# A change to a kernel

A Trainium2 kernel in raw Bass. Each change is traced through the code before it is run; then its result is given, and at the end why.

## The inputs

From the reference program:

~~~python
kernel_name = 'mk_gnn_preln_d1_gnn_r8_b86b4c'
_drawn_inputs = setup_inputs
def setup_inputs(seed: int=0):
    np.random.seed(seed)
    _w = jnp.asarray
    def _rec_inputs():
        import jax
        import jax.numpy as jnp
        _gk = jax.random.key(seed)
        x = -0.000202 + 1 * jax.random.normal(jax.random.fold_in(_gk, 1), (12500, 64), jnp.float32)
        src = jax.random.randint(jax.random.fold_in(_gk, 2), (400000,), 0, 12500, jnp.int32)
        dst = jax.random.randint(jax.random.fold_in(_gk, 3), (400000,), 0, 12500, jnp.int32)
        _o = jnp.argsort(dst, stable=True)
        src = src[_o]
        dst = dst[_o]
        return (x, src, dst)
    x, src, dst = _rec_inputs()
    def _L0_gnn_setup():
        import jax, jax.numpy as jnp
        import numpy as np
        N = 12500
        E = 150000
        D = 64
        L = 3
        key = jax.random.key(seed)
        ks = jax.random.split(key, 8)
        s = 1.0 / np.float32(np.sqrt(D))
        x = jax.random.normal(ks[0], (N, D), jnp.float32)
        edge_index = jax.random.randint(ks[1], (2, E), 0, N, dtype=jnp.int32)
        W1 = jax.random.normal(ks[2], (L, D, D), jnp.float32) * s
        b1 = jnp.zeros((L, D), jnp.float32)
        W2 = jax.random.normal(ks[3], (L, D, D), jnp.float32) * s
        b2 = jnp.zeros((L, D), jnp.float32)
        Wf = jax.random.normal(ks[4], (D, D), jnp.float32) * s
        bf = jnp.zeros((D,), jnp.float32)
        return {'x': x, 'edge_index': edge_index, 'W1': W1, 'b1': b1, 'W2': W2, 'b2': b2, 'Wf': Wf, 'bf': bf}
    _L0_gnn_all = _L0_gnn_setup()
    _L0_gnn_in = {k: v for k, v in _L0_gnn_all.items() if k in ('W1', 'b1', 'W2', 'b2', 'Wf', 'bf')}
    del _L0_gnn_all
    return {'x': x, 'src': src, 'dst': dst, 'L0_gnn_W1': _L0_gnn_in['W1'], 'L0_gnn_b1': _L0_gnn_in['b1'], 'L0_gnn_W2': _L0_gnn_in['W2'], 'L0_gnn_b2': _L0_gnn_in['b2'], 'L0_gnn_Wf': _L0_gnn_in['Wf'], 'L0_gnn_bf': _L0_gnn_in['bf']}
def setup_inputs(seed=0):
    import zlib
    import numpy as np
    out = dict(_drawn_inputs(seed))
    spreads = {'L0_gnn_b1': (0.0, 0.1), 'L0_gnn_b2': (0.0, 0.1), 'L0_gnn_bf': (0.0, 2.0)}
    factors = {'x': 119.276}
    for name, (base, spread) in spreads.items():
        noise = np.random.default_rng([zlib.crc32(name.encode()), seed]).standard_normal(out[name].shape)
        drawn = base * np.exp(spread * noise) if base else spread * noise
        out[name] = jnp.asarray(drawn.astype(out[name].dtype))
    for name, factor in factors.items():
        out[name] = (out[name] * factor).astype(out[name].dtype)
    return out
~~~

## The kernel

This version passes the check below. Parts that the changes do not touch are left out, as marked.

~~~python
from contextlib import ExitStack
import numpy as np
import concourse.bass as bass
from concourse import mybir
from concourse.alu_op_type import AluOpType as ALU
F32, F16, F8 = mybir.dt.float32, mybir.dt.float16, mybir.dt.float8e4
I32, U16, U8 = mybir.dt.int32, mybir.dt.uint16, mybir.dt.uint8
ACT = mybir.ActivationFunctionType
AX = mybir.AxisListType
ds = bass.ds
P = 128
N, D, L, E = 12500, 64, 3, 400000
KT = -(-N // P)
NP = KT * P
TAIL = N - (KT - 1) * P
HALF = NP // 2
HALF_T = KT // 2
REST = (N - (HALF_T - 1) * 2 * P) // 2
HROWS = 2
HI = 32
LP = 25
HBYTES = LP * HI * 4
ROWB = HROWS * HBYTES
WIN = 128
WT = NP // 2 // P
EVENS = -(-WT // 2)
def pair_at(place):
    return 2 * place if place < EVENS else 2 * (place - EVENS) + 1
GRAN = 16
EP = 125
EC = E // EP
FAN = EC // GRAN
LAST_START = (E - WIN) // GRAN
KG = 7
GROUPS = WT // KG
KINDS = 3
RK_UNIT = 16.0
COUNT_UNIT = 2.0 ** -9
WEIGHT_UNIT = 2.0 ** -6
NIBBLE = 16
BUILD = WT
HG = 4
SLOTS = 2
HW = P // HG
QN = 8
QW = P // QN
FEW = 4
FEW_FROM = 32
PITCH = 512 // 8
WORDS = 2 * 13
CPITCH = WORDS + 2
COLS = 2 * WORDS + 1
PSLOTS = 2
TURNED = 3
LAG = 2
WR = 6
NB = 448
SBB = 2
SBC = NB * SBB * 2
SBH = SBC // 2
SBT = SBC // P
SB = NP // SBC
CK = 7
CH = KT // CK
RING = 4
ROUND = 2
ROUNDS = CH // ROUND
UNITS = ROUNDS * SB
AHEAD = KG + 1
FUSED = BUILD - AHEAD
RING0 = 4
MB = 4
BLOCKS = -(-HALF_T // MB)
FINISH = [(0, 4), (4, 3)]
WIDE = 2
SLOT_LOADS = [len(range(s, CH, RING)) for s in range(RING)]
EARLY = {1: CH - 4, 2: CH - 2}
EARLY_PEAKS = {1: 2 * (SB - 2), 2: 2 * (SB - 1)}
SCALED = 2.0 ** 10
SCALED_LIMIT = 2.0 ** 15
EPS = 1e-5
LN_SUM_TO_MEAN = 1.0 / D
CONSTANTS = 12
CAST_AT = [0, 2]
X_PIECES = [(0, 3), (3, 4), (4, 7)]
def gnn_kernel(nc, x, src, dst, W1, b1, W2, b2, Wf, bf, out):
    ctx = ExitStack()
    with ctx:
        def sb(name, shape, dt):
            return ctx.enter_context(nc.sbuf_tensor(name, shape, dt))
        def sem(name):
            return ctx.enter_context(nc.semaphore(name))
        def scratch(name, shape, dt):
            return nc.dram_tensor(name, shape, dt, kind="Internal").ap()
# ... lines 95 to 108 left out
        W2b = sb("W2b", [P, L, P], F32)
# ... lines 110 to 113 left out
        message_bias = sb("message_bias", [P, L, D], F32)
# ... lines 115 to 117 left out
        ones = sb("ones", [P, P], F32)
# ... lines 119 to 127 left out
        peak = sb("peak", [P, BUILD], F32)
# ... lines 129 to 140 left out
        uS = sb("uS", [P, MB * P], F32)
        b1_next = sb("b1_next", [P, L], F32)
        bf_last = sb("bf_last", [P, D], F32)
        ARENA = 107008
        arena = sb("arena", [P, ARENA], U8)
        def view(at, shape, dt, rows=P):
            size = {F32: 4, I32: 4, F16: 2, U16: 2, U8: 1}[dt]
            n = size * int(np.prod(shape))
            assert at % 4 == 0 and at + n <= ARENA
            v = arena[0:rows, at:at + n].bitcast(dt)
            if len(shape) == 2:
                v = v.rearrange("p (a b) -> p a b", a=shape[0])
            if len(shape) == 3:
                v = v.rearrange("p (a b c) -> p a b c", a=shape[0], b=shape[1])
            return v, at + n
# ... lines 156 to 165 left out
        def by_units(a):
            return a.rearrange("p (c g) -> p c g", g=GRAN)
# ... lines 168 to 200 left out
        def ring(slot):
            return ring0[:, slot, :] if slot < RING0 else ring_last
        so_far = msg[:].rearrange("p k d -> p (k d)").rearrange("p (s b n) -> p s b n", s=SB, b=SBB)
        def kept_sums(st, b):
            return so_far[:, st, b, :]
# ... lines 206 to 226 left out
        ps = ctx.enter_context(nc.psum_tensor("ps", [P, 8, 512], F32))
# ... lines 228 to 250 left out
        def link(ins, eng):
            chain[0] += 1
            ins.then_inc(s["vector_chain"], 1)
            eng.wait_ge(s["vector_chain"], chain[0])
        passed = {e: sem(f"waits_passed_{e}") for e in ("sync", "scalar", "tensor", "gpsimd")}
        def wait_alone(eng, semaphore, value):
            eng.wait_ge(semaphore, value)
            if not isinstance(value, int):
                eng.sem_inc(passed[{"SP": "sync", "Activation": "scalar", "PE": "tensor", "Pool": "gpsimd"}[eng.engine.name]], 1)
        TILE_SIGNALS = {"tensor": [3] + [6] * (L - 1) + [4], "scalar": [2] + [4] * (L - 1) + [3],
                        "vector": [2] + [3] * (L - 1) + [3], "loaded": [16] + [32] * (L - 1) + [48],
                        "stored": [16] + [32] * (L - 1) + [16]}
        EDGE_CHUNKS = E // P
        BOTH = (slice(0, 2 * EVENS), slice(2 * EVENS, KT))
        WEIGHT_LOADS = 16
        def tiles_before(kind, l, t):
            each = TILE_SIGNALS[kind]
            return t * each[l + 1] + KT * sum(each[:l + 1])
        def general(eng, tile, edges):
            eng.wait_ge(s["verdict"], 1)
            fine = eng.value_load(good_i[0:1, 0:1], min_val=0, max_val=1)
            with eng.If(fine < 1):
                for l in range(-1, L):
                    if tile is not None:
                        with eng.Fori(0, KT - 1) as i:
                            tile(l, i)
                        tile(l, KT - 1)
                    if edges is not None and l < L - 1:
                        edges(l + 1)
        halves = msg[:].rearrange("p (k w) d -> p k w d", w=2)
        stacked_h0 = parts[:].rearrange("p k c -> p (k c)").bitcast(F32).rearrange("p (k w d) -> p k w d", w=2, d=D)
        key_bank = ps[:, 3, :].bitcast(F16)[:, 0:KINDS * P].rearrange("p (j c) -> p j c", j=KINDS)
        def product(quarter):
            bank = 4 + 2 * (quarter % PSLOTS)
            return ps[:, bank:bank + 2, :].rearrange("p two n -> p (two n)").rearrange("p (c n) -> p c n", n=PITCH)
        both_products = ps[:, 4:8, :].rearrange("p b n -> p (b n)").rearrange("p (q c n) -> p q c n", q=PSLOTS, n=PITCH)
        SCALE_AT = 2 * BLOCKS + 2
        FUSE_AT = SCALE_AT + 10
        def parts_at(k):
            n = k - SCALE_AT
            if n == 2:
                return (0, 1)
            return (n // 2,) if n % 2 == 0 and 2 <= n // 2 < CH else ()
        def unit_of(j):
            return j - AHEAD if j >= AHEAD else -1
        def half(n):
            return slice(n * D, (n + 1) * D)
        def exchanged(u, b):
            return b * (ROUNDS - 2 - min(u // SB, ROUNDS - 2)) % 2
        def swapped(l, b):
            return b * l % 2
        def chunks_before(g):
            return UNITS * ROUND + g * CH
        TAIL_UNITS = UNITS - FUSED
        def used_before(g):
            return TAIL_UNITS + g * (CH - 1)
        def fan(n):
            return ps[:, (n + 1) % 2 * 4:(n + 1) % 2 * 4 + 4, :].rearrange("p b n -> p (b n)").rearrange(
                "p (c n) -> p c n", n=256)[:, 0:KG, :]
        block = ctx.enter_context(nc.Block())
        @block.sync
        def _(sp):
            def edge_rows(a):
                return a.rearrange("(p c) -> p c", p=EP)
# ... lines 315 to 319 left out
            def pairs(a, odd):
                return a[0:whole, :].rearrange("(k two p w) d -> two p k (w d)", two=2, p=P, w=2)[odd]
            def last_pair(a):
                return a[whole:N, :].rearrange("(p w) d -> p (w d)", w=2)
# ... lines 324 to 335 left out
            def store_h0(odd):
                h0_rows = stacked_h0.rearrange("p k w d -> p k (w d)")
                sp.wait_ge(s["h0_made"], BLOCKS if odd else -(-EVENS // MB))
                if odd:
                    sp.dma_start(pairs(h0_dram, 1), h0_rows[:, EVENS:WT, :]).then_inc(s["h0_stored"], 16)
                else:
                    sp.dma_start(pairs(h0_dram, 0), h0_rows[:, 0:EVENS - 1, :]).then_inc(s["h0_stored"], 16)
                    sp.dma_start(h0_dram[whole:NP, :].rearrange("(p w) d -> p (w d)", w=2),
                                 h0_rows[:, EVENS - 1, :]).then_inc(s["h0_stored"], 16)
            def store_counts(k):
                sp.wait_ge(s["counts_turned"], k + 1)
                j, h = k // HG, k % HG
                for d in range(2):
                    for r in range(HROWS):
                        q = (d * HROWS + r) * HI
                        sp.dma_start(counts_dram[j * 2 + d, h * HW:(h + 1) * HW, r * HBYTES:(r + 1) * HBYTES],
                                     ctile[q:q + HI, k % TURNED, :]).then_inc(counts_stored[k % TURNED], 16)
            def load_round(n):
                u, c = n // ROUND, n % ROUND
                if c == 0 and u % SB == 0:
                    groups = HG * KG * (u // SB + 1)
                    for slot in range(TURNED):
                        sp.wait_ge(counts_stored[slot], 64 * len(range(slot, groups, TURNED)))
                if n >= RING0:
                    sp.wait_ge(s["counts_unpacked"], n - RING0 + 1)
                sp.dma_start(ring0[:, n % RING0, :].rearrange("p (k n) -> p k n", k=CK),
                             counts_rows[ROUND * (u // SB) + c][:, :, u % SB * SBH:(u % SB + 1) * SBH]).then_inc(
                    round_loaded[n % RING0], 16)
# ... lines 364 to 400 left out
            def stretch_rows(a, st, piece, mine):
                lo, hi = X_PIECES[piece]
                place = st * KG + lo
                mine = mine.rearrange("p (k w) d -> p k (w d)", w=2)
                if place <= EVENS - 1 < place + hi - lo:
                    assert hi - lo == 1
                    return last_pair(a), mine[0:REST, lo, :]
                odd = int(place >= EVENS)
                k = place - odd * EVENS
                return pairs(a, odd)[:, k:k + hi - lo, :], mine[:, lo:hi, :]
            def load_x(st):
                for piece in range(len(X_PIECES)):
                    frm, to = stretch_rows(x, st, piece, x_t)
                    sp.dma_start(to, frm).then_inc(s["x_again"], 16)
            def store_out(st):
                sp.wait_ge(s["out_made"], 2 * (st + 1))
                for piece in range(len(X_PIECES)):
                    to, frm = stretch_rows(out, st, piece, out_t)
                    sp.dma_start(to, frm).then_inc(s["out_stored"], 16)
# ... lines 420 to 449 left out
            def edges(l):
                sp.wait_ge(gs["stored"], tiles_before("stored", l, 0))
                sp.wait_ge(gs["zeros_made"], 1)
                sp.dma_start(agg_dram.rearrange("(k p) d -> p k d", p=P), msg[:]).then_inc(gs["agg_cleared"], 16)
                sp.wait_ge(gs["agg_cleared"], 16 * (l + 1))
                with sp.Fori(0, EDGE_CHUNKS) as c:
                    sp.dma_start(e_dst, dst[ds(c * P, P)].unsqueeze(1)).then_inc(es[l]["dst_loaded"], 16)
                    sp.dma_start(e_src, src[ds(c * P, P)].unsqueeze(1)).then_inc(es[l]["src_loaded"], 16)
                    wait_alone(sp, es[l]["added"], c * 16 + 16)
            general(sp, tile, edges)
        @block.gpsimd
        def _(pool):
            nc.gpsimd.memset(msg[:, 2 * EVENS - 2:2 * EVENS, :], 0.0).then_inc(s["x_padded"], 1)
            nc.gpsimd.memset(ones[:], 1.0).then_inc(s["constants_made"], 1)
            for blocks in (W1b, W2b, Wfb):
                nc.gpsimd.memset(blocks[:], 0.0).then_inc(s["blocks_cleared"], 1)
# ... lines 466 to 468 left out
            for a in (node_less, row_base):
                for to, count, base in ((a[:, 0:EVENS], EVENS, 0), (a[:, EVENS:WT], WT - EVENS, 2 * P)):
                    nc.gpsimd.iota(to, pattern=[[4 * P, count]], base=base, channel_multiplier=2,
                                   allow_small_or_imprecise_dtypes=True).then_inc(s["constants_made"], 1)
            nc.gpsimd.iota(row_iota[:], pattern=[[1, P]], base=0, channel_multiplier=0,
                           allow_small_or_imprecise_dtypes=True).then_inc(s["constants_made"], 1)
            nc.gpsimd.iota(word_iota[:], pattern=[[1, WORDS]], base=0, channel_multiplier=0,
                           allow_small_or_imprecise_dtypes=True).then_inc(s["constants_made"], 1)
            pool.wait_ge(s["constants_made"], 7)
            nc.gpsimd.tensor_scalar(node_less[:], node_less[:], 1.0, -0.5, ALU.mult, ALU.add).then_inc(s["constants_made"], 1)
# ... lines 479 to 488 left out
            def gather(t):
                if t % KG == 0 or t < WR:
                    pool.wait_ge(s["starts_found"], min(t // KG, 1) + 1)
                if t >= WR:
                    pool.wait_ge(s["keys_turned"], t - WR + 1)
                pool.indirect_dma_start(win[:, t % WR, :], None, edges_dram.rearrange("(r f) -> r f", f=2 * GRAN),
                                        bass.IndirectOffsetOnAxis(ap=start_i[:, t:t + 1], axis=0)).then_inc(
                    windows_gathered[t % WR], 16)
            def share_peak(l):
                pool.wait_ge(s["peak_made"], l + 1)
                nc.gpsimd.partition_all_reduce(scal[:, l, 1:2], scal[:, l, 0:1], P, bass.bass_isa.ReduceOp.max).then_inc(
                    s["peak_shared"], 1)
            def weigh(k):
                h = k % HG
                pairs = hot_c[:, k % SLOTS, :, 0:WORDS].bitcast(I32)
                pool.wait_ge(s["keys_kept"], k // 2 + 1)
                pool.wait_ge(s["cols_made"], k + 1)
                nc.gpsimd.tensor_tensor(pairs, pairs,
                                        weight_now[:, h * HW:(h + 1) * HW].unsqueeze(2).to_broadcast([P, HW, WORDS // 2]),
                                        ALU.mult).then_inc(s["hots_made"], 1)
# ... lines 509 to 519 left out
            def edges(l):
# ... lines 521 to 523 left out
                with pool.Fori(0, EDGE_CHUNKS) as c:
# ... lines 525 to 531 left out
                    pool.indirect_dma_start(agg_dram, bass.IndirectOffsetOnAxis(ap=e_to, axis=0), e_agg, None,
                                            bounds_check=NP - 1, oob_is_err=False).then_inc(es[l]["added"], 16)
            general(pool, None, edges)
        @block.vector
        def _(dve):
# ... lines 537 to 549 left out
            def node_steps(n):
                places = range(n * KG, (n + 1) * KG)
                for run in ([p for p in places if p < EVENS], [p for p in places if p >= EVENS]):
                    if run:
                        a, b = run[0], run[-1] + 1
                        last = v.tensor_scalar(step[0:EP, a * P:b * P], nodes[:, 0:(b - a) * P], float(2 * P * pair_at(a)), tops,
                                               ALU.add, ALU.is_gt)
                last.then_inc(s["steps_made"], 1)
# ... lines 558 to 575 left out
            def find_starts(groups):
                t = slice(groups.start * KG, groups.stop * KG)
                dve.wait_ge(s["fans_counted"], groups.stop)
                link(v.scalar_tensor_tensor(start_f[:, t], signs[:, t], 0.5, rows_before[:, t], ALU.mult, ALU.add), dve)
                link(v.tensor_scalar(start_f[:, t], start_f[:, t], FAN / 2 - FAN - 1.0, 0.0, ALU.add, ALU.max), dve)
                v.tensor_scalar(start_i[:, t], start_f[:, t], float(LAST_START), None, ALU.min).then_inc(s["starts_found"], 1)
            find_starts(range(0, 1))
            less, var, inv, tmp = (stat[:, j, :] for j in range(4))
# ... lines 584 to 604 left out
            def compare_keys(out, numbers, width, key):
                shape = [P, key.shape[1], width // 2, 2]
                return v.tensor_tensor(out, numbers.rearrange("p (m two) -> p m two", two=2).unsqueeze(1).to_broadcast(shape),
                                       key.unsqueeze(2).to_broadcast(shape), ALU.is_equal)
            def turn_counts(k):
                dve.wait_ge(s["batch_kept"], 2 * k + 2)
                if k >= TURNED:
                    dve.wait_ge(counts_stored[k % TURNED], 64 * (k // TURNED))
                v.transpose(ctile[:, k % TURNED, :].bitcast(I32), stage[:, k % 2, :].bitcast(I32)).then_inc(s["counts_turned"], 1)
            def make_hots(k):
                j, h, slot = k // HG, k % HG, k % SLOTS
                u, w = h // 2, slice(h % 2 * HW, (h % 2 + 1) * HW)
                if h % 2 == 0:
                    dve.wait_ge(s["keys_kept"], j * 2 + u + 1)
                if k >= SLOTS:
                    dve.wait_ge(s["batch_multiplied"], 2 * (k - SLOTS) + 2)
                words = hot_c[:, slot, :, 0:WORDS].rearrange("p c (m two) -> p c m two", two=2)
                compare_keys(words.bitcast(U16), word_iota[:], WORDS, key_now[:, u, 1, w, :]).then_inc(s["cols_made"], 1)
                few = FEW if k >= FEW_FROM else 0
                compare_keys(hot_r[:, slot, few:HW, :].rearrange("p c (m two) -> p c m two", two=2), row_iota[:], P,
                             key_now[:, u, 0, w.start + few:w.stop, :]).then_inc(s["rows_made"], 1)
            def keep_message(m):
                n = min(MB, HALF_T - m * MB)
                if m == 0:
                    dve.wait_ge(s["weights_fused"], 1)
                dve.wait_ge(s["message0_done"], m + 1)
                to = halves[:, m * MB:m * MB + n, :, :]
                v.tensor_tensor(to, ps[:, 2, 0:n * P].rearrange("p (k w d) -> p k w d", w=2, d=D),
                                message_bias[:, 0:1, :].unsqueeze(1).to_broadcast([P, n, 2, D]), ALU.add).then_inc(
                    s["message_kept"], 1)
                dve.wait_ge(s["message_kept"], m + 1)
                v.tensor_reduce(peak[:, m:m + 1], to, AX.XYZ, ALU.max, apply_absolute_value=True).then_inc(
                    s["peak_found"], 1)
            def unpack_low(n):
                dve.wait_ge(round_loaded[n % RING0], 16 * (n // RING0 + 1))
                u, c = n // ROUND, n % ROUND
                if u and c == 0:
                    dve.wait_ge(s["chunks_multiplied"], u)
                elif u:
                    dve.wait_ge(s["sums_done"], SBB * u)
                v.tensor_scalar(spread[:, n % WIDE, 0, :].bitcast(U16), ring0[:, n % RING0, :].bitcast(U16), 0x0F0F, None,
                                ALU.bitwise_and)
            def unpack_high(n):
                v.tensor_scalar(spread[:, n % WIDE, 1, :].bitcast(U16), ring0[:, n % RING0, :].bitcast(U16), 4, 0x0F0F,
                                ALU.logical_shift_right, ALU.bitwise_and).then_inc(s["counts_unpacked"], 1)
            def judge_piece(n):
                if n == 0:
                    dve.wait_ge(s["batch_kept"], BUILD * QN)
                rows = row_edges[:, n * BUILD * QN // KG:(n + 1) * BUILD * QN // KG, :]
                v.tensor_reduce(counted_edges[:, 0, n:n + 1], rows, AX.XY, ALU.add)
                last = v.tensor_reduce(counted_edges[:, 1, n:n + 1], rows, AX.XY, ALU.max)
                if n == KG - 1:
                    link(last, dve)
            def judge():
                v.tensor_reduce(good[:, 0:1], counted_edges[:, 0, :], AX.X, ALU.add)
                link(v.tensor_reduce(good[:, 1:2], counted_edges[:, 1, :], AX.X, ALU.max), dve)
                link(v.tensor_scalar(good[:, 1:2], good[:, 1:2], NIBBLE - 1.0, None, ALU.is_le), dve)
            def find_peak(l, found, peaks):
                dve.wait_ge(s["peak_found"], found)
                v.tensor_reduce(scal[:, l, 0:1], peak[:, 0:peaks], AX.X, ALU.max).then_inc(s["peak_made"], 1)
            def make_scale(l):
                c = [scal[:, l, j:j + 1] for j in range(8)]
                if l:
                    dve.wait_ge(s["peak_shared"], l)
                else:
                    dve.wait_ge(s["peak_spread"], 1)
                    c[1] = ps[:, 2, P:P + 1]
                link(v.tensor_scalar(c[2], c[1], 2.0 ** -100, None, ALU.max), dve)
                link(v.tensor_scalar(c[3].bitcast(I32), c[2].bitcast(I32), 0x7F800000, None, ALU.bitwise_and), dve)
                link(v.reciprocal(c[4], c[3]), dve)
                link(v.tensor_scalar(c[6], c[3], 1.0 / SCALED / COUNT_UNIT, None, ALU.mult), dve)
                v.tensor_scalar(c[5], c[4], SCALED, None, ALU.mult).then_inc(s["scale_made"], 1)
            def lower_parts(l, n):
                t = slice(n * CK, (n + 1) * CK)
                dve.wait_ge(s["scale_made"], l + 1)
                dve.wait_ge(s["upper_made"], l * CH + n + 1)
                v.scalar_tensor_tensor(parts[:, t, D:P], msg[:, t, :], scal[:, l, 5:6], parts[:, t, 0:D], ALU.mult,
                                       ALU.subtract).then_inc(s["parts_made"], 1)
            def check_scale(l):
                dve.wait_ge(s["peak_found"], BLOCKS + l * 2 * SB)
                link(v.tensor_reduce(fits[:, l, 0:1], peak[:, EARLY_PEAKS[l]:2 * SB], AX.X, ALU.max), dve)
                link(v.tensor_scalar(fits[:, l, 1:2], fits[:, l, 0:1], scal[:, l, 5:6], SCALED_LIMIT, ALU.mult, ALU.is_le), dve)
# ... lines 687 to 729 left out
            def add_own(i, b):
                dve.wait_ge(s["hidden0_kept"], BLOCKS)
                dve.wait_ge(s["sums_read"], i * 2 + b + 1)
                if i:
                    dve.wait_ge(s["own_done"], 2 * i)
                cols = slice(b * NB, (b + 1) * NB)
                v.tensor_tensor(U[:, cols], zP[:, cols], hT[:, i * SBH + b * NB:i * SBH + (b + 1) * NB], ALU.add).then_inc(
                    s["u_added"], 1)
            def finish(l, i, w):
# ... lines 739 to 741 left out
                if l < L - 1:
# ... lines 743 to 747 left out
                    v.tensor_reduce(peak[:, ds(i * 2 + w, 1)], to, AX.XYZ, ALU.max,
                                    apply_absolute_value=True).then_inc(s["peak_found"], 1)
                else:
                    to, old = (a.rearrange("p (k w) d -> p k w d", w=2)[:, first:first + n, :, :] for a in (out_t, x_t))
# ... lines 752 to 757 left out
                    dve.wait_ge(s["m_done"], g * 2 + 2)
                    v.tensor_tensor(to, to, bank, ALU.add).then_inc(s["out_made"], 1)
            def stretch(l, i, before, last=False):
                read_sums(*before)
                first = before[0] < l
# ... lines 763 to 792 left out
                if not (last and l == L - 1):
                    unpack(i, l, 0, 1)
                if last and l < L - 1:
                    lower_parts(l + 1, EARLY[l + 1] - 1)
            for k in range(BUILD * HG):
                j, h = k // HG, k % HG
                u = unit_of(j)
                make_hots(k)
                if k >= LAG:
                    turn_counts(k - LAG)
                if h == 0 and u >= 0:
                    unpack_high(ROUND * u)
                    unpack_low(ROUND * u + 1)
                if h == 1 and u >= 0:
                    unpack_high(ROUND * u + 1)
                if h == 3 and 0 <= unit_of(j + 1) < FUSED:
                    unpack_low(ROUND * unit_of(j + 1))
                if k >= 3 and k % 2 == 1 and k // 2 - 1 < BLOCKS:
                    keep_message(k // 2 - 1)
                if k == SCALE_AT - 1:
                    find_peak(0, BLOCKS, BLOCKS)
                if k == SCALE_AT:
                    dve.wait_ge(s["peak_turned"], 1)
                    v.tensor_reduce(scal[0:1, 0, 7:8], ps[0:1, 2, 0:P], AX.X, ALU.max).then_inc(s["peak_row"], 1)
                if k == SCALE_AT + 1:
                    make_scale(0)
                for n in parts_at(k - 2):
                    lower_parts(0, n)
                if k == FUSE_AT + 2:
                    dve.wait_ge(s["weights_fused"], 2)
                    v.tensor_tensor(bf_last[:], bfrow[:], ps[:, 2, 3 * P + L:3 * P + L + D], ALU.add).then_inc(
                        s["weights_fused"], 1)
            turn_counts(BUILD * HG - 2)
            unpack_tail(ROUND * FUSED)
            turn_counts(BUILD * HG - 1)
            unpack_tail(ROUND * FUSED + 1)
            unpack_tail(ROUND * FUSED + 2)
# ... lines 830 to 880 left out
            def edges(l):
                with dve.Fori(0, EDGE_CHUNKS) as c:
# ... lines 883 to 891 left out
                    dve.wait_ge(es[l]["vector"], c * 7 + 4)
                    v.tensor_reduce(e_seen, e_before, AX.X, ALU.add).then_inc(es[l]["vector"], 1)
                    dve.wait_ge(es[l]["vector"], c * 7 + 5)
                    v.scalar_tensor_tensor(e_to, e_seen, 65536.0, e_srcf, ALU.mult, ALU.add).then_inc(
# ... lines 896 to 901 left out
        def _(act):
# ... lines 903 to 911 left out
            for to, frm in weights:
                if to.ndim == 3 and to.shape[0] == P and frm.ndim == 2:
                    to = to.rearrange("p l d -> p (l d)")
                with nc.allow_non_contiguous_dma(reason="192 biases"):
                    act.dma_start(to, frm).then_inc(s["weights_loaded"], 16)
            act.wait_ge(s["constants_made"], CONSTANTS)
            def count_fans(n):
                t = slice(n * KG, (n + 1) * KG)
                act.wait_ge(s["fans_made"], n + 1)
                if n >= 2:
                    act.wait_ge(s["fans_counted"], n - 1)
                for k in range(KG):
                    a.activation(sign_out[:, n % 2, k, :], fan(n)[:, k, 0:FAN], ACT.Sign, scale=-1.0,
                                 bias=node_less[:, n * KG + k:n * KG + k + 1], accum_out=signs[:, n * KG + k:n * KG + k + 1])
                a.copy(rows_before[:, t], fan(n)[:, :, FAN]).then_inc(s["fans_counted"], 1)
            for n in range(GROUPS):
                count_fans(n)
                if n in CAST_AT:
                    half = CAST_AT.index(n)
                    c = slice(half * FAN // 2, (half + 1) * FAN // 2)
                    act.wait_ge(s["columns_cut"], half + 1)
                    a.copy(pk_column[:, c, :], by_units(e5)[:, c, :]).then_inc(s["columns_kept"], 1)
            def copy_weights():
                act.wait_ge(s["weights_loaded"], 16 * WEIGHT_LOADS)
                for l in range(L):
                    a.activation(b2_wide[:, l, :], ones[0:D, :], ACT.Copy, scale=b2s[0:D, l:l + 1])
                act.wait_ge(s["weights_turned"], 1)
                a.copy(turned, ps[:, 2, 0:L * P]).then_inc(s["weights_copied"], 1)
            def keep_message_weights():
                act.wait_ge(s["message_weights_made"], 1)
                a.copy(W2b[:], ps[:, 2, 0:L * P].rearrange("p (l c) -> p l c", l=L))
                a.copy(message_bias[:], ps[:, 1, 0:L * D].rearrange("p (l d) -> p l d", l=L)).then_inc(s["weights_fused"], 1)
            copy_weights()
            keep_message_weights()
            def make_h0(m):
                for k in range(2 * MB * m, min(2 * MB * (m + 1), KT)):
                    last = a.activation(stacked_h0[:, k // 2, k % 2, :], msg[:, k, :], ACT.Relu, scale=stat[:, 2, k:k + 1],
                                        bias=stat[:, 0, k:k + 1])
                last.then_inc(s["h0_made"], 1)
            def relate_rows(t):
                act.wait_ge(windows_gathered[t % WR], 16 * (t // WR + 1))
                if t:
                    act.wait_ge(s["keys_turned"], t)
                a.copy(keys_row[:].rearrange("p j (c g) -> p j c g", g=GRAN), win_keys[:, t % WR, :, :, :])
                a.activation(by_units(rk_now[:]), win_row[:, t % WR, :, :], ACT.Identity, scale=1.0 / RK_UNIT,
                             bias=row_base[:, t:t + 1]).then_inc(s["rows_relative"], 1)
            def keep_keys(t, u):
                if t:
                    act.wait_ge(s["rows_made"], (t - 1) * HG + 2 * u + 2)
                    act.wait_ge(s["hots_made"], (t - 1) * HG + 2 * u + 2)
                act.wait_ge(s["keys_turned"], t + 1)
                a.copy(key_now[:, u, :, :, :], key_bank[:, 0:2, u * P // 2:(u + 1) * P // 2].unsqueeze(3).to_broadcast(
                    [P, 2, P // 2, 2]))
                a.activation(few_now[:, 2 * u:2 * u + 2, :], key_bank[:, 0, u * P // 2:(u + 1) * P // 2].rearrange(
                    "p (h c) -> p h c", h=2)[:, :, 0:FEW], ACT.Copy, scale=-1.0)
                a.copy(weight_now[:, u * P // 2:(u + 1) * P // 2], key_bank[:, 2, u * P // 2:(u + 1) * P // 2]).then_inc(
                    s["keys_kept"], 1)
            relate_rows(0)
# ... lines 970 to 975 left out
            def keep_h0(m):
                n = min(MB, HALF_T - m * MB) * P
                act.wait_ge(s["h0_turned"], m + 1)
                a.copy(hT[:, m * MB * P:m * MB * P + n], ps[:, 1, 0:n]).then_inc(s["h0_kept"], 1)
            make_h0(1)
            def find_few_distances(k):
                if k == FEW_FROM:
                    act.wait_ge(s["keys_kept"], 2 * (k // HG) + 1)
                else:
                    act.wait_ge(s["few_made"], k - FEW_FROM)
                for c in range(FEW):
                    last = a.activation(few_far[:, c, :], row_iota[:], ACT.Abs, bias=few_now[:, k % HG, c:c + 1])
                last.then_inc(s["few_far_found"], 1)
            def make_few_rows(k):
                act.wait_ge(s["few_far_found"], k - FEW_FROM + 1)
                a.activation(hot_r[:, k % SLOTS, 0:FEW, :], few_far[:], ACT.Relu, scale=-RK_UNIT, bias=1.0).then_inc(
                    s["few_made"], 1)
            def keep_batch(q):
                h = q // 2
                if q % 2 == 0 and h >= 2:
                    act.wait_ge(s["counts_turned"], h - 1)
                act.wait_ge(s["batch_multiplied"], q + 1)
                to = stage[:, h % 2, :].rearrange("p (m g two) -> p g m two", g=HI, two=2)[:, q % 2 * QW:(q % 2 + 1) * QW, :, :]
                a.activation(to, product(q)[:, :, 0:2 * LP].rearrange("p c (m two) -> p c m two", two=2), ACT.Copy,
                             scale=1.0 / WEIGHT_UNIT)
                if q % 2:
                    a.activation(row_edges[:, q - 1:q + 1, :], both_products[:, :, :, COLS - 1], ACT.Copy).then_inc(s["batch_kept"], 2)
            def keep_sums(u, b):
                act.wait_ge(s["sums_done"], SBB * u + b + 1)
                if u < SB:
                    act.wait_ge(s["parts_made"], ROUND * (u + 1))
                a.activation(kept_sums(u % SB, b), ps[:, b, 0:NB], ACT.Copy,
                             scale=scal[:, 0, 6:7] if u >= UNITS - 2 * SB else 1.0).then_inc(s["sums_kept"], 1)
            def keep_weights():
                act.wait_ge(s["weights_multiplied"], 1)
                for l in range(L - 1):
                    a.copy(W1b[:, l + 1, :], ps[:, 2, l * P:(l + 1) * P])
                    a.activation(b1_next[:, l:l + 1], ps[:, 2, 3 * P + l:3 * P + l + 1], ACT.Identity, bias=b1s[:, l + 1:l + 2])
                a.copy(Wfb[:], ps[:, 2, (L - 1) * P:L * P]).then_inc(s["weights_fused"], 1)
            def upper_parts(l, n):
                t = slice(n * CK, (n + 1) * CK)
                if l == 1:
                    if n < CH - ROUND:
                        act.wait_ge(s["sums_done"], SBB * (FUSED + 1))
                    else:
                        act.wait_ge(s["sums_done"], SBB * UNITS)
                    act.wait_ge(s["m_kept"], 2 * (n // ROUND + 1))
                if l == 2:
                    last = SB - 1
                    if n < CH - 1:
                        act.wait_ge(s["counts_used"], used_before(last) + n + 1)
                    else:
                        act.wait_ge(s["sums_done"], (UNITS + SB) * SBB)
                    if n >= EARLY[l]:
                        act.wait_ge(s["m_kept"], 2 * l * SB)
                a.activation(parts[:, t, 0:D], msg[:, t, :], ACT.Copy, scale=scal[:, l, 5:6]).then_inc(s["upper_made"], 1)
            for k in range(BUILD * HG):
                j, h = k // HG, k % HG
                b = (k - 1) % HG - (HG - SBB)
                if k and unit_of((k - 1) // HG) >= 0 and b >= 0:
                    keep_sums(unit_of((k - 1) // HG), b)
                if h == 0 and j < BUILD - 1:
                    relate_rows(j + 1)
                if FEW_FROM <= k + 1 < BUILD * HG:
                    find_few_distances(k + 1)
                keep_batch(2 * k)
                if FEW_FROM <= k + 1 < BUILD * HG:
                    make_few_rows(k + 1)
                keep_batch(2 * k + 1)
                if k % 2 == 0 and k // 2 < BLOCKS:
                    if k // 2 + 2 < BLOCKS:
                        make_h0(k // 2 + 2)
                    keep_h0(k // 2)
                if k == 1:
                    act.wait_ge(s["weights_loaded"], 16 * WEIGHT_LOADS)
                if k % 2 == 1 and k // 2 < BLOCKS:
                    m, n = k // 2, min(MB, HALF_T - k // 2 * MB) * P
                    act.wait_ge(s["hidden0_done"], m + 1)
                    if m:
                        act.wait_ge(s["message0_done"], m)
                    a.activation(hT[:, m * MB * P:m * MB * P + n], ps[:, 0, 0:n], ACT.Identity, bias=b1s[:, 0:1])
                    a.activation(uS[:, 0:n], ps[:, 0, 0:n], ACT.Relu, bias=b1s[:, 0:1]).then_inc(s["hidden0_kept"], 1)
                if h in (1, 3) and j < BUILD - 1:
                    keep_keys(j + 1, h // 2)
                for n in parts_at(k):
                    if n == 0:
                        act.wait_ge(s["message_kept"], BLOCKS)
                        act.wait_ge(s["scale_made"], 1)
                        act.wait_ge(s["h0_stored"], 48)
                    upper_parts(0, n)
                if k == FUSE_AT + 1:
                    keep_weights()
            keep_sums(FUSED - 1, SBB - 1)
            for b in range(SBB):
                keep_sums(FUSED, b)
            def epilogue(l, i):
                g = i + l * SB
                for b in range(2):
                    cols = slice(b * NB, (b + 1) * NB)
                    act.wait_ge(s["sums_read" if l else "u_added"], g * 2 + b + 1)
                    a.activation(U[:, cols], U[:, cols], ACT.Relu).then_inc(s["u_kept"], 1)
                for b in range(2 if l < L - 1 else 0):
                    act.wait_ge(s["own_done"], g * 2 + b + 1)
                    a.activation(hT[:, ds(i * SBH + b * NB, NB)], ps[:, 4 + b, 0:NB], ACT.Identity,
                                 bias=b1_next[:, l:l + 1]).then_inc(s["own_kept"], 1)
                    a.activation(V[:, b * NB:(b + 1) * NB], ps[:, 4 + b, 0:NB], ACT.Relu,
                                 bias=b1_next[:, l:l + 1]).then_inc(s["v_kept"], 1)
# ... lines 1083 to 1103 left out
            def tile(l, i):
                pe_before = tiles_before("tensor", l, i)
                relu, plain = ACT.Relu, ACT.Identity
                act.wait_ge(gs["tensor"], pe_before + 1)
                a.copy(zT_g, ps[0:D, 0, 0:P]).then_inc(gs["scalar"], 1)
                if l >= 0:
                    act.wait_ge(gs["tensor"], pe_before + 2)
# ... lines 1111 to 1118 left out
        def _(pe):
            t = nc.tensor
            pe.wait_ge(s["shift_made"], 1)
            pe.wait_ge(s["firsts_made"], 1)
            t.matmul(ps[0:EP, 0, 0:FAN], shift, firsts, start=True, stop=True).then_inc(s["firsts_shifted"], 1)
            pe.wait_ge(s["rises_made"], 1)
            for n in range(GROUPS):
# ... lines 1126 to 1134 left out
            def turn_keys(n):
                pe.wait_ge(windows_gathered[n % WR], 16 * (n // WR + 1))
                pe.wait_ge(s["rows_relative"], n + 1)
                if n:
                    pe.wait_ge(s["keys_kept"], 2 * n)
                t.transpose(key_bank[:, 0, :], rk_now[:], ident16[:])
                for j in range(2):
                    last = t.transpose(key_bank[:, 1 + j, :], keys_row[:, j, :], ident16[:])
                last.then_inc(s["keys_turned"], 1)
            def turn_weights():
                pe.wait_ge(s["weights_loaded"], 16 * WEIGHT_LOADS)
                for l in range(L):
                    last = t.transpose(ps[:, 2, l * P:(l + 1) * P], W2b[:, l, :], ident[:])
                last.then_inc(s["weights_turned"], 1)
            def make_message_weights():
                pe.wait_ge(s["weights_copied"], 1)
                for l in range(L):
                    t.matmul(ps[:, 2, l * P:(l + 1) * P], turned[:, l * P:(l + 1) * P], W1b[:, l, :], start=True, stop=True)
                    last = t.matmul(ps[:, 1, l * D:(l + 1) * D], b2_wide[:, l, :], W1s[0:D, l, :], start=True, stop=True)
                last.then_inc(s["message_weights_made"], 1)
# ... lines 1155 to 1158 left out
            def turn_h0(m):
                pe.wait_ge(s["h0_made"], m + 1)
                if m:
                    pe.wait_ge(s["h0_kept"], m)
                for c in range(min(MB, HALF_T - m * MB)):
                    last = t.transpose(ps[:, 1, c * P:(c + 1) * P],
                                       stacked_h0[:, MB * m + c, :, :].rearrange("p w d -> p (w d)"), ident[:])
                last.then_inc(s["h0_turned"], 1)
# ... lines 1167 to 1174 left out
                        pe.wait_ge(s["batch_kept"], q - PSLOTS + 1)
                    for c in range(QW):
                        w = q % 2 * QW + c
                        last = t.matmul(product(q)[:, c, 0:COLS], hot_r[:, slot, w, :], hot_c8[:, slot, w, 0:COLS], start=True,
                                        stop=True)
                    last.then_inc(s["batch_multiplied"], 1)
            def make_hidden(m):
                n = min(MB, HALF_T - m * MB) * P
                if m == 0:
                    pe.wait_ge(s["weights_loaded"], 16 * WEIGHT_LOADS)
                else:
                    pe.wait_ge(s["hidden0_kept"], m)
                pe.wait_ge(s["h0_kept"], m + 1)
                t.matmul(ps[:, 0, 0:n], W1b[:, 0, :], hT[:, m * MB * P:m * MB * P + n], start=True, stop=True).then_inc(
                    s["hidden0_done"], 1)
            def make_message(m):
                if m == 0:
                    pe.wait_ge(s["weights_fused"], 1)
                pe.wait_ge(s["hidden0_kept"], m + 1)
                if m:
                    pe.wait_ge(s["message_kept"], m)
                for c in range(min(MB, HALF_T - m * MB)):
                    last = t.matmul(ps[:, 2, c * P:(c + 1) * P], uS[:, c * P:(c + 1) * P], W2b[:, 0, :], start=True, stop=True)
                last.then_inc(s["message0_done"], 1)
            def add_kept(u):
                for b in range(SBB):
                    for r in range(2):
                        t.matmul(ps[half(r ^ b), b, 0:NB], ident[half(r), half(r)], kept_sums(u % SB, b)[half(r)], start=True,
                                 stop=False)
            def multiply_tile(tile, wide, k, b, exchange, start, stop):
                at = k * SBH + b * NB
                for part in range(2):
                    for c in range(2):
                        last = t.matmul(ps[half(c), b, 0:NB], parts[:, tile, half(part)],
                                        spread[:, wide, c ^ exchange, at:at + NB].bitcast(F8), start=start and part == 0,
                                        stop=stop and part == 1)
                return last
            def multiply_chunk(u, c, b):
                for k in range(CK):
                    last = multiply_tile((ROUND * (u // SB) + c) * CK + k, c, k, b, exchanged(u, b),
                                         (u < SB or u >= UNITS - SB) and c == 0 and k == 0, c == ROUND - 1 and k == CK - 1)
                return last
            def add_bank(u, h):
                c, b = h // SBB, h % SBB
                if h == 0:
# ... lines 1220 to 1222 left out
                    else:
                        pe.wait_ge(s["hidden0_kept"], BLOCKS)
                    if u >= SB:
                        add_kept(u)
# ... lines 1227 to 1232 left out
            def multiply_weights():
                pe.wait_ge(s["scale_made"], 1)
                for l in range(L):
                    later = W1b[:, l + 1, :] if l < L - 1 else Wfb[:]
                    t.matmul(ps[:, 2, l * P:(l + 1) * P], turned[:, l * P:(l + 1) * P], later, start=True, stop=True)
                    if l < L - 1:
                        t.matmul(ps[:, 2, 3 * P + l:3 * P + l + 1], later, b2s[:, l:l + 1], start=True, stop=True)
                t.matmul(ps[:, 2, 3 * P + L:3 * P + L + D], b2_wide[:, L - 1, :], Wfs[:], start=True, stop=True).then_inc(
                    s["weights_multiplied"], 1)
            for k in range(BUILD * HG):
# ... lines 1243 to 1245 left out
                if k == SCALE_AT:
                    pe.wait_ge(s["peak_made"], 1)
                    t.matmul(ps[0:1, 2, 0:P], scal[:, 0, 0:1], ident[:], start=True, stop=True).then_inc(s["peak_turned"], 1)
                multiply_group(k)
                if k == SCALE_AT:
                    pe.wait_ge(s["peak_row"], 1)
                    t.matmul(ps[:, 2, P:P + 1], ones[0:1, :], scal[0:1, 0, 7:8], start=True, stop=True).then_inc(
                        s["peak_spread"], 1)
                if k % 2 == 0 and k // 2 < BLOCKS:
# ... lines 1255 to 1313 left out
            MLP_AT = {2: (2,), 3: (4,), 4: (5,)}
            pe.wait_ge(s["weights_fused"], 3)
            for u in range(FUSED, UNITS):
                i = u - (UNITS - SB)
# ... lines 1318 to 1343 left out
            def tile(l, i):
# ... lines 1345 to 1349 left out
                if l >= 0:
                    t.matmul(ps[0:D, 1, 0:P], W1s[0:D, l, :], zT_g, start=True, stop=True).then_inc(gs["tensor"], 1)
                    wait_alone(pe, gs["scalar"], act_before + 2)
                    t.matmul(ps[0:D, 2, 0:P], W2s[:, l, :], uT_g, start=True, stop=True).then_inc(gs["tensor"], 1)
                    if l < L - 1:
                        t.matmul(ps[:, 3, 0:D], uT_g, W2s[:, l, :], start=True, stop=True).then_inc(gs["tensor"], 1)
                    wait_alone(pe, gs["scalar"], act_before + 3)
                    h = hT_g
                if l < L - 1:
                    t.matmul(ps[0:D, 4, 0:P], W1s[0:D, l + 1, :], h, start=True, stop=True).then_inc(gs["tensor"], 1)
                    wait_alone(pe, gs["scalar"], act_before + TILE_SIGNALS["scalar"][l + 1])
                    t.matmul(ps[:, 5, 0:D], vT_g, W2s[:, l + 1, :], start=True, stop=True).then_inc(gs["tensor"], 1)
                else:
                    t.matmul(ps[:, 5, 0:D], h, Wfs[:], start=True, stop=True).then_inc(gs["tensor"], 1)
            def edges(l):
                with pe.Fori(0, EDGE_CHUNKS) as c:
                    wait_alone(pe, es[l]["vector"], c * 7 + 2)
                    t.matmul(ps[:, 6, 0:P], ones[:], e_diag, start=True, stop=True).then_inc(es[l]["tensor"], 1)
                    wait_alone(pe, es[l]["vector"], c * 7 + 3)
                    wait_alone(pe, es[l]["messages"], c * 16 + 16)
                    t.matmul(ps[:, 7, 0:D], e_same, e_msg, start=True, stop=True).then_inc(es[l]["tensor"], 1)
            general(pe, tile, edges)
_INS = ["x", "src", "dst", "L0_gnn_W1", "L0_gnn_b1", "L0_gnn_W2", "L0_gnn_b2", "L0_gnn_Wf", "L0_gnn_bf"]
def kernel(**inputs):
# ... lines 1374 to 1379 left out
    for name in _INS:
        a = _np.ascontiguousarray(inputs[name])
        arrays[f"in_{name}_dram"] = a
        args.append(nc.dram_tensor(f"in_{name}_dram", a.shape, _mybir.dt.from_np(a.dtype), kind="ExternalInput").ap())
    args.append(nc.dram_tensor("out_dram", (N, D), _mybir.dt.float32, kind="ExternalOutput").ap())
# ... lines 1385 to 1388 left out
~~~

## The check

Each version is built for the chip and then run in the instruction-level simulator with its race detector on. The run must end, and the outputs must be finite and agree with the reference within bounds. A version can fail by a data race, a semaphore race, a deadlock, NaN or inf, wrong values, a read of memory that it has not written, or a refusal by the build. The simulator fills memory that was never written with NaN and refuses most reads of bytes that still belong to an earlier tile.

## Change 1, to the kernel above

~~~diff
--- before.py
+++ after.py
@@ -623,18 +623,11 @@
                 few = FEW if k >= FEW_FROM else 0
                 compare_keys(hot_r[:, slot, few:HW, :].rearrange("p c (m two) -> p c m two", two=2), row_iota[:], P,
                              key_now[:, u, 0, w.start + few:w.stop, :]).then_inc(s["rows_made"], 1)
-            def keep_message(m):
+            def peak_of_message(m):
                 n = min(MB, HALF_T - m * MB)
-                if m == 0:
-                    dve.wait_ge(s["weights_fused"], 1)
-                dve.wait_ge(s["message0_done"], m + 1)
-                to = halves[:, m * MB:m * MB + n, :, :]
-                v.tensor_tensor(to, ps[:, 2, 0:n * P].rearrange("p (k w d) -> p k w d", w=2, d=D),
-                                message_bias[:, 0:1, :].unsqueeze(1).to_broadcast([P, n, 2, D]), ALU.add).then_inc(
-                    s["message_kept"], 1)
                 dve.wait_ge(s["message_kept"], m + 1)
-                v.tensor_reduce(peak[:, m:m + 1], to, AX.XYZ, ALU.max, apply_absolute_value=True).then_inc(
-                    s["peak_found"], 1)
+                v.tensor_reduce(peak[:, m:m + 1], halves[:, m * MB:m * MB + n, :, :], AX.XYZ, ALU.max,
+                                apply_absolute_value=True).then_inc(s["peak_found"], 1)
             def unpack_low(n):
                 dve.wait_ge(round_loaded[n % RING0], 16 * (n // RING0 + 1))
                 u, c = n // ROUND, n % ROUND
@@ -808,7 +801,7 @@
                 if h == 3 and 0 <= unit_of(j + 1) < FUSED:
                     unpack_low(ROUND * unit_of(j + 1))
                 if k >= 3 and k % 2 == 1 and k // 2 - 1 < BLOCKS:
-                    keep_message(k // 2 - 1)
+                    peak_of_message(k // 2 - 1)
                 if k == SCALE_AT - 1:
                     find_peak(0, BLOCKS, BLOCKS)
                 if k == SCALE_AT:
@@ -1000,6 +993,11 @@
                              scale=1.0 / WEIGHT_UNIT)
                 if q % 2:
                     a.activation(row_edges[:, q - 1:q + 1, :], both_products[:, :, :, COLS - 1], ACT.Copy).then_inc(s["batch_kept"], 2)
+            def keep_message(m):
+                n = min(MB, HALF_T - m * MB)
+                act.wait_ge(s["message0_done"], m + 1)
+                a.copy(halves[:, m * MB:m * MB + n, :, :],
+                       ps[:, 2, 0:n * P].rearrange("p (k w d) -> p k w d", w=2, d=D)).then_inc(s["message_kept"], 1)
             def keep_sums(u, b):
                 act.wait_ge(s["sums_done"], SBB * u + b + 1)
                 if u < SB:
@@ -1039,6 +1037,8 @@
                 if FEW_FROM <= k + 1 < BUILD * HG:
                     find_few_distances(k + 1)
                 keep_batch(2 * k)
+                if k >= 3 and k % 2 == 1 and k // 2 - 1 < BLOCKS:
+                    keep_message(k // 2 - 1)
                 if FEW_FROM <= k + 1 < BUILD * HG:
                     make_few_rows(k + 1)
                 keep_batch(2 * k + 1)
@@ -1190,11 +1190,14 @@
             def make_message(m):
                 if m == 0:
                     pe.wait_ge(s["weights_fused"], 1)
-                pe.wait_ge(s["hidden0_kept"], m + 1)
                 if m:
                     pe.wait_ge(s["message_kept"], m)
-                for c in range(min(MB, HALF_T - m * MB)):
-                    last = t.matmul(ps[:, 2, c * P:(c + 1) * P], uS[:, c * P:(c + 1) * P], W2b[:, 0, :], start=True, stop=True)
+                n = min(MB, HALF_T - m * MB)
+                t.matmul(ps[:, 2, 0:n * P].rearrange("p (k d) -> p k d", d=D), ones[0:1, :],
+                         message_bias[0:1, 0:1, :].to_broadcast([1, 2 * n, D]), start=True, stop=False)
+                pe.wait_ge(s["hidden0_kept"], m + 1)
+                for c in range(n):
+                    last = t.matmul(ps[:, 2, c * P:(c + 1) * P], uS[:, c * P:(c + 1) * P], W2b[:, 0, :], start=False, stop=c == n - 1)
                 last.then_inc(s["message0_done"], 1)
             def add_kept(u):
                 for b in range(SBB):
~~~

### Trace

1. The hunks in order.
- Hunk 1 (vector): `keep_message` becomes `peak_of_message`. The bias add from `ps[:, 2]` into `halves`, its `message_kept` increment, and the waits on `weights_fused` and `message0_done` go. The reduce into `peak[:, m]` stays.
- Hunk 2 (vector loop): the call is renamed, at the same k.
- Hunk 3 (scalar): a new `keep_message` copies `ps[:, 2, 0:n*P]` into `halves` and increments `message_kept`.
- Hunk 4 (scalar loop): it is called after `keep_batch(2 * k)` at odd k ≥ 3.
- Hunk 5 (tensor): a new one-row matmul of `ones` and `message_bias` seeds bank 2 with `start=True`. The `hidden0_kept` wait moves after it, and the message matmuls become `start=False`.

2. Constants. KT = 98, HALF_T = 49, BLOCKS = 13, SCALE_AT = 28. For m = 0..11, n = 4; for m = 12, n = 1. The scalar `keep_message(m)` runs at k = 2m+3, so at 3, 5, ..., 27. `message_kept` still totals 13, so `act.wait_ge(s["message_kept"], BLOCKS)` at k = 30 is met.

3. Are the seed's operands legal?
- Stationary `ones[0:1, :]` is [1,128] and moving is [1, 8, 64], both fp32 SBUF starting at partition 0. The `peak_spread` matmul has the same stationary operand.
- The output is [128, 8, 64], 512 fp32, exactly one bank. At m = 12 it is [128, 2, 64].
- The moving operand has a step of 0 on its middle dim. Whether TensorE accepts that, the Trainium skill does not say. This stays an open build risk, not a finding.

4. Who writes the seed's inputs first?
- `message_bias` is written by `a.copy(message_bias[:], ...).then_inc(s["weights_fused"], 1)`, and `make_message(0)` has `pe.wait_ge(s["weights_fused"], 1)` ahead of the seed.
- `ones` is read earlier by `copy_weights` on scalar after `act.wait_ge(s["constants_made"], CONSTANTS)`, so that same `weights_fused` signal follows the memset.
- The same signal follows the scalar read of bank 2 into `W2b`, so the seed at m = 0 does not overwrite unread weights.

5. Are the values right? `b2_wide[:, l, :]` holds `b2s[k]` in every column, so each partition of `message_bias` holds the same row, and row 0 stands for all. The seed writes that row to 128 partitions × 2n groups of 64 columns. The Trainium skill, PSUM — Partial Sum Buffer, states that a first matmul clears the bank's written-bits and sets those of its own columns, and that a later matmul without the flag adds where they are set. Columns 0..n·128 are all set, so each c adds onto the bias. The arithmetic equals the old add.

6. Bank 2 between tensor and scalar. At m = 0 the copy waits for `message0_done` ≥ 1, attached to the last matmul. At m = 1 the seed waits for `message_kept` ≥ 1, attached to the copy. At m = 12 the values are 13 and 12. The moved `hidden0_kept` wait still precedes every read of `uS`, and the seed does not read `uS`. After m = 12 the `peak_turned` matmul waits `peak_made` 1, which follows `peak_found` 13, which follows `message_kept` 13. That chain holds.

7. Can the new scalar wait deadlock? At k = 2m+3 scalar blocks for `message0_done` ≥ m+1 before `keep_batch(2k+1)`. Until now it waited for that value later in the same trip: block m+1 has `act.wait_ge(s["message0_done"], m)` with its own m, after `keep_batch(2 * k + 1)`. A cycle needs `make_message(m)` to sit behind a tensor wait on `batch_kept` ≥ 2k+1, which is q = 2k+2, in `multiply_group(k+1)`. The call site of `make_message` is left out. In the passing code, vector waits `message0_done` m+1 at trip 2m+3, before `make_hots(2m+4)`, whose rows group 2m+4 multiplies. So `make_message(m)` is issued before group 2m+4's matmuls. Its own needs, `hidden0_kept` m+1 (scalar k = 2m+1) and `message_kept` m (scalar k = 2m+1), come earlier. No cycle appears from this side.

8. Vector now waits `message_kept` m+1 at trip 2m+3. Scalar reaches it after `keep_batch(4m+6)`, which needs `batch_multiplied` 4m+7, hence `make_hots(2m+3)`, already issued. It also needs `counts_turned` ≥ 2m+2, given by `turn_counts(2m+1)` in the same vector trip, before the wait. From k = 31 the `few` waits apply, beyond k = 27. `keep_sums` needs `unit_of` ≥ 0, so j ≥ 8, also beyond. This closes without a deadlock.

9. `msg` has a new writer. The copy for block m writes `halves[:, 4m:4m+n]`, which is `msg[:, 8m:8m+2n, :]`. Earlier readers of those rows are `make_h0(m)` on scalar. They are ordered by signals: `h0_made` m+1 → `turn_h0` → `h0_turned` → `keep_h0` → `h0_kept` → `make_hidden` → `hidden0_done` → `hidden0_kept` → `message0_done` m+1, which the copy waits for. The vector statistics over `msg` feed `make_h0` through `stat`; those lines are left out. The DMA load of x and the `x_padded` memset precede `make_h0`'s read of the same rows.

10. Later readers of `msg`.
- `peak_of_message` waits `message_kept` m+1.
- `upper_parts(0, n)` runs after the wait for 13, so the same-engine read after write has a semaphore.
- `lower_parts` runs on vector after its own wait for 13 at k = 27.
- `keep_sums` overwrites `msg` only after `parts_made`.

11. Waits removed from vector.
- `weights_fused` ≥ 1 guarded the read of `message_bias`, which vector no longer makes at layer 0.
- Later vector reads of `message_bias` in `finish` are left out, but vector passes `message_kept` ≥ 1 at k = 3, which follows `weights_fused` 1 through tensor. It also waits `weights_fused` 2 at k = 40.
- `message0_done` is implied by `message_kept`.
- `weights_fused` increments: 1 from scalar, 2 from scalar after `weights_multiplied`, 3 from vector after waiting for 2. Their order is unchanged.

12. Semaphore ambiguity. `message_kept` now has one producer, scalar, and increment m+1 depends on `message0_done` m+1, which depends on increment m. Each wait value has a single meaning.

13. Neighbours on scalar. Before the copy, `keep_batch(2k)` reads bank 4-5 and writes `stage`; after it, `keep_batch(2k+1)` reads banks 4-7. Neither touches bank 2 or `msg`. Vector reads bank 2 only at k = 28, 29 and 40, each behind a tensor signal that follows the last copy. The copy is fp32 to fp32, PSUM to SBUF, with matching shape [128, n, 2, 64].

14. Weighing. No race, cycle or value error follows from the printed lines. The riskiest new access is the seed matmul overwriting bank 2, closed by `pe.wait_ge(s["message_kept"], m)` and by `pe.wait_ge(s["weights_fused"], 1)` at m = 0. The remaining doubt is the zero-step moving operand of step 3. The version is expected to pass.

Verdict before the run: it passes the check (chance of passing: 77 in 100).

### Result

The version passed the check. It also gave the right result on a Trainium2 chip.

## Why change 1 passed

A near version failed with a data race:

~~~text
PsumBankConflict: PSUM bank conflict (core 0): Activation READ(ps) and the earlier DVE READ(ps) both use PSUM bank 2, partitions 0-31, and nothing orders them: the earlier instruction is DVE instruction #166 and engine Activation is only synchronized with DVE instructions through #165.
Prior Instruction I-3010 : DVE TensorReduce wait:S[message0_done]>=1 out=[dt.float32@peak_set:[[49, 128], [1, 1]]] in=[dt.float32@ps_set+1024:[[4096, 128], [1, 512]]] op=AluOpType.max axis=AxisListType.X apply_absolute_value=True  update:S[peak_found]++1
[cut]
~~~

From that version to this one:

~~~diff
--- before.py
+++ after.py
@@ -626,7 +626,7 @@
             def peak_of_message(m):
                 n = min(MB, HALF_T - m * MB)
-                dve.wait_ge(s["message0_done"], m + 1)
-                v.tensor_reduce(peak[:, m:m + 1], ps[:, 2, 0:n * P], AX.X, ALU.max, apply_absolute_value=True).then_inc(
-                    s["peak_found"], 1)
+                dve.wait_ge(s["message_kept"], m + 1)
+                v.tensor_reduce(peak[:, m:m + 1], halves[:, m * MB:m * MB + n, :, :], AX.XYZ, ALU.max,
+                                apply_absolute_value=True).then_inc(s["peak_found"], 1)
             def unpack_low(n):
                 dve.wait_ge(round_loaded[n % RING0], 16 * (n // RING0 + 1))
@@ -1038,4 +1038,6 @@
                     find_few_distances(k + 1)
                 keep_batch(2 * k)
+                if k >= 3 and k % 2 == 1 and k // 2 - 1 < BLOCKS:
+                    keep_message(k // 2 - 1)
                 if FEW_FROM <= k + 1 < BUILD * HG:
                     make_few_rows(k + 1)
@@ -1054,6 +1056,4 @@
                     a.activation(hT[:, m * MB * P:m * MB * P + n], ps[:, 0, 0:n], ACT.Identity, bias=b1s[:, 0:1])
                     a.activation(uS[:, 0:n], ps[:, 0, 0:n], ACT.Relu, bias=b1s[:, 0:1]).then_inc(s["hidden0_kept"], 1)
-                if k >= 3 and k % 2 == 1 and k // 2 - 1 < BLOCKS:
-                    keep_message(k // 2 - 1)
                 if h in (1, 3) and j < BUILD - 1:
                     keep_keys(j + 1, h // 2)
@@ -1193,5 +1193,4 @@
                 if m:
                     pe.wait_ge(s["message_kept"], m)
-                    pe.wait_ge(s["peak_found"], m)
                 n = min(MB, HALF_T - m * MB)
                 t.matmul(ps[:, 2, 0:n * P].rearrange("p (k d) -> p k d", d=D), ones[0:1, :],
~~~

The change could most easily have broken at PSUM bank 2, which `make_message` fills and a second engine must empty. The deciding rule comes from the Trainium skill, PSUM — Partial Sum Buffer: two engines on one bank and quadrant at once collide, reads against reads included. The message states the same rule.

In the near version two readers were released by one signal. Vector ran `dve.wait_ge(s["message0_done"], m + 1)` and reduced `ps[:, 2, 0:n * P]`, which is I-3010 with `wait:S[message0_done]>=1`, so m = 0. The message names the other party only as an Activation read of bank 2. Of the printed scalar reads of that bank only the copy in `keep_message(0)` fits, and it waits on the same semaphore: the reads in `count_fans` and the weight copies precede `weights_fused` 1, and the later reads follow `peak_found` 1 through TensorE. Its `pe.wait_ge(s["peak_found"], m)` held back TensorE only, and left the two readers unordered.

In the passing version the copy is the one reader of each message block. Vector waits with `dve.wait_ge(s["message_kept"], m + 1)` and reduces `halves` in SBUF. The seed matmul of the next block waits with `pe.wait_ge(s["message_kept"], m)`, so the `peak_found` wait is no longer needed. The original kernel was safe for the same reason, with vector as the single reader. The values hold because the seed's `start=True` sets the written-bits of all n·128 columns, and the `start=False` matmuls add onto the bias.

The trace in hindsight. Steps 6, 10 and 13 decided it: the copy alone reads each message block in bank 2, and vector reduces `halves` behind `message_kept`. Step 13's "Vector reads bank 2 only at k = 28, 29 and 40" is wider than the printed lines prove: FUSE_AT is 38, so 40 holds, but `finish` also reads a `bank` whose definition is left out, so "only" is proven for the build loop alone. Its "each behind a tensor signal" is false at k = 40: that read waits on `weights_fused` 2, which scalar raises in `keep_weights` after its own reads of bank 2. Step 7's "Until now it waited for that value later in the same trip" fails at m = 12, because `k // 2 < BLOCKS` is false at k = 27 and scalar had no wait for `message0_done` 13 there. Step 7 rested on the left-out call site of `make_message`; steps 9 and 11 rested on left-out vector lines. The doubt of step 3 is settled: the zero-step moving operand built, passed, and gave the right result on the chip.

To carry over. When a PSUM evacuation is split between VectorE and ScalarE, list every reader of that bank and check that no two engines reading the same quadrant are left unordered, as when both are released only by the same matmul signal. The second engine can read the SBUF copy, or the bank itself, behind the copier's semaphore.
